# A change to a kernel

A Trainium2 kernel in raw Bass. Each change is traced through the code before it is run; then its result is given, and at the end why.

## The inputs

The reference program's inputs, by name, type and shape:

~~~text
L0_attn_x: float32 [8, 512, 128]
L0_attn_W_qkv: float32 [128, 384]
L0_ffn_gate_weight: float32 [32, 128]
L0_ffn_e_score_correction_bias: float32 [32]
L0_ffn_experts_gate_up: float32 [32, 128, 128]
L0_ffn_experts_down: float32 [32, 128, 64]
L0_ffn_shared_gate_w: float32 [128, 128]
L0_ffn_shared_up_w: float32 [128, 128]
L0_ffn_shared_down_w: float32 [128, 128]
L1_attn_q_w: float32 [128, 128]
L1_attn_q_b: float32 [128]
L1_attn_k_w: float32 [128, 128]
L1_attn_k_b: float32 [128]
L1_attn_v_w: float32 [128, 128]
L1_attn_v_b: float32 [128]
L1_attn_o_w: float32 [128, 128]
L1_attn_o_b: float32 [128]
L1_attn_qn_scale: float32 [128]
L1_attn_kn_scale: float32 [128]
L1_ffn_w_gate: int32 [384, 128]
L1_ffn_w_up: int32 [384, 128]
L1_ffn_w_down: int32 [128, 384]
~~~

## The kernel

This version passes the check below. Parts that the changes do not touch are left out, as marked.

~~~python
import math
from contextlib import ExitStack
import concourse.bass as bass
from concourse import mybir
F32 = mybir.dt.float32
F32R = mybir.dt.float32r
BF16 = mybir.dt.bfloat16
U32 = mybir.dt.uint32
I32 = mybir.dt.int32
ALU = mybir.AluOpType
ACT = mybir.ActivationFunctionType
AX = mybir.AxisListType
P = 128
NB = 8
T = 512
NT = T // P
H = 16
HD = P // H
HG = 4
NG = H // HG
CT = P // HG
PER_O = 2
NO = NG // PER_O
SLOT = CT // PER_O
# ... lines 25 to 30 stand in the diff
UN = 2
NU = NG * NT * (HG // UN)
PSLOTS = 4
NE = NG * NT
E = 32
EI = 64
NPAIR = E // 2
FF = NPAIR + 1
# ... lines 39 to 52 left out
HH = H // 2
# ... lines 54 to 56 left out
STATS_AT = 16
# ... lines 58 to 68 left out
TURNS = [t for n in range(S1_N) for t in [g for g, at in GUEST_AT.items() if at == n] + [n]]
# ... lines 70 to 91 left out
def s1_range(u, second):
    at = lambda k: -(-S1_N * k // (2 * NU))
    return range(at(2 * u + second), at(2 * u + second + 1))
# ... lines 95 to 98 left out
def layernorm_buffers(ctx, nc, name):
    def sb(n, shape):
        return ctx.enter_context(nc.sbuf_tensor(f"{name}_{n}", shape, F32))
    def sem(n):
        return ctx.enter_context(nc.semaphore(f"{name}_{n}"))
    return {"st": sb("st", [P, NT, 6]), "mv": sb("mv", [P, NT, 2]), "ve": sb("ve", [P, NT]),
            "rstd": sb("rstd", [P, NT]), "gate": sb("gate", [P, 1]),
            "dve": sem("ln_dve"), "pool": sem("ln_pool"), "centred": sem("ln_centred"), "x_done": sem("x_done")}
def layernorm_stats(nc, dve, ln, b, y):
    for k in range(NT):
        nc.vector.bn_stats(ln["st"][:, k, :], y[:, k, :]).then_inc(ln["dve"], 1)
    dve.wait_ge(ln["dve"], 2 * NT * b + NT)
    nc.vector.memset(ln["gate"][:, :], 0.0)
    for k in range(NT):
        nc.vector.bn_aggr(ln["mv"][:, k, :], ln["st"][:, k, :]).then_inc(ln["dve"], 1)
def layernorm_apply(nc, dve, g, ln, b, y):
    X = g["X"]
    dve.wait_ge(ln["pool"], 2 * b + 2)
    for k in range(NT):
        ins = nc.vector.tensor_scalar(X[:, b, k, :], y[:, k, :], ln["mv"][:, k, 0:1], ln["rstd"][:, k:k + 1],
                                      ALU.subtract, ALU.mult)
    ins.then_inc(ln["x_done"], 1)
def layernorm_apply_pool(nc, pool, g, ln, b, y, gate=None):
    spread = [P, NT, P]
    pool.wait_ge(ln["pool"], 2 * b + 2)
    nc.gpsimd.tensor_tensor(y[:, :, :], y[:, :, :], ln["mv"][:, :, 0:1].broadcast_to(spread),
                            ALU.subtract).then_inc(ln["centred"], 1)
    pool.wait_ge(ln["centred"], b + 1)
    if gate is not None:
        nc.gpsimd.tensor_tensor(gate[:, :], g["zero"][:, :], g["zero"][:, :], ALU.add)
    nc.gpsimd.tensor_tensor(g["X"][:, b, :, :], y[:, :, :], ln["rstd"][:, :].unsqueeze(2).broadcast_to(spread),
                            ALU.mult).then_inc(ln["x_done"], 1)
def layernorm_pool(nc, pool, g, ln, b):
    pool.wait_ge(ln["dve"], 2 * NT * (b + 1))
# ... lines 133 to 138 stand in the diff
    at = (kt * H + h) * CT + SLOT * (h // HG % PER_O == 0)
    return flat[:, at:at + CT]
def output_parts(ps):
    return ps.rearrange("p (k j q c) -> p k j q c", k=NT, j=HG, q=PER_O)
def outputs_of(att, n):
    size = PER_O * HG * HD
    return att[:, :, n * size:(n + 1) * size].rearrange("p k (q j c) -> p k j q c", q=PER_O, j=HG)
def divide_outputs(nc, att, n, o, rec, done):
    to, spread = outputs_of(att, n), [P, NT, HG, HD]
    for q in range(PER_O):
        ins = nc.vector.tensor_tensor(to[:, :, :, q, :], o[:, :, :, q, 0:HD],
                                      rec[:, :, :, q].unsqueeze(3).broadcast_to(spread), ALU.mult)
    ins.then_inc(done, 1)
def scale_turned(nc, dve, turned, rec, rows, n, ready, value, rec_done, done):
    parts = turned[:, :].rearrange("p (k q c) -> p k q c", q=PER_O, c=SLOT)
    dve.wait_ge(ready, value)
    nc.vector.tensor_scalar_add(rec[:, :, :], parts[:, :, :, HD], RENORM_EPS).then_inc(rec_done, 1)
    dve.wait_ge(rec_done, 3 * n + 1)
    nc.vector.reciprocal(rec[:, :, :], rec[:, :, :]).then_inc(rec_done, 1)
    dve.wait_ge(rec_done, 3 * n + 2)
    nc.vector.tensor_tensor(parts, parts, rec[:, :, :].unsqueeze(3).broadcast_to([P, T // CT, PER_O, SLOT]),
                            ALU.mult).then_inc(rec_done, 1)
    dve.wait_ge(rec_done, 3 * n + 3)
# ... lines 162 to 166 left out
def write_first_pairs(sp, scratch, parts, n, done):
    dst = scratch.rearrange("r p t -> p r t")
    for k in range(2):
        src = parts[:, n, 0:2, :] if n == 0 else parts[:, n, 1 + k:2 + k, :].broadcast_to([P, 2, T])
        sp.dma_start(dst[:, 2 * k:2 * k + 2, :], src).then_inc(done, 16)
def write_last_pairs(sp, scratch, parts, n, done):
    dst = scratch.rearrange("r p t -> p r t")
    sp.dma_start(dst[:, 4:6, :], parts[:, n, 0:3:2, :]).then_inc(done, 16)
# ... lines 175 to 177 left out
def read_pairs(sp, scratch, dst, grp, done, halves=range(2)):
    for i in halves:
        src = bass.AP(tensor=scratch.tensor, offset=(i * HH + 2 * grp) * T, ap=[[H * T, QKR], [1, 2 * T]])
        sp.dma_start(dst[HALF * i:HALF * i + QKR, 2 * grp:2 * grp + 2, :], src).then_inc(done, 16)
def split_in_parts(eng, ops, src, rest, parts, k, split, parts_done, zero=None):
    first, last = (0, 2) if k % 2 == 0 else (2, 0)
    def copy(dst, a):
        if zero is None:
            return ops.tensor_copy(dst, a)
        return ops.tensor_tensor(dst, a, zero, ALU.add)
    copy(parts[:, first, :], src).then_inc(split, 1)
    eng.wait_ge(split, 3 * k + 1)
    ops.tensor_tensor(rest, src, parts[:, first, :], ALU.subtract).then_inc(split, 1)
# ... lines 191 to 193 left out
    ops.tensor_tensor(parts[:, last, :], rest, parts[:, 1, :], ALU.subtract).then_inc(parts_done, 1)
# ... lines 195 to 205 left out
def attention0(outer, nc, g, x_t, w_qkv, select, load_more, more_in, e, m, wide):
    X, ident = g["X"], g["ident"]
    scratch = [[nc.dram_tensor(f"parts_{n}{i}", [PAIRS, P, T], BF16).ap() for i in range(2)] for n in "qk"]
    with ExitStack() as ctx:
        def sb(name, shape, dt=F32):
            return ctx.enter_context(nc.sbuf_tensor("a0_" + name, shape, dt))
        def sem(name):
            return outer.enter_context(nc.semaphore("a0_" + name))
        def at_top(name, shape, at):
            return nc.alloc_sbuf_tensor_at("a0_" + name, shape, F32 if at >= 2 * HH * T * 2 else BF16, offset=wide + at)
# ... lines 216 to 220 left out
        v_size = SLOT + NT * H * CT
        va = [at_top("va0", [P, v_size], 2 * size), sb("va1", [P, v_size])]
        qk, rest = (at_top(name, [P, 2, T], 2 * size + v_size * 4 + i * 2 * T * 4) for i, name in enumerate(("qk", "rest")))
        parts = e["parts0"]
        prob = sb("prob", [P, PSLOTS, UN, T])
        osb = [sb("osb0", [P, T]), e["dsb"]]
# ... lines 227 to 232 stand in the diff
        mparts = sb("mparts", [HH * NT * PARTS, P], BF16)
        identb = sb("identb", [P, P], BF16)
        rec, att, ln = e["rec"], e["y"], e["ln0"]
        ps_s = ctx.enter_context(nc.psum_tensor("a0_ps_s", [P, 2, UN, T], F32))
        ps_f = ctx.enter_context(nc.psum_tensor("a0_ps_f", [P, FB, T], F32))
# ... lines 238 to 244 left out
        stack_in = [sem(f"stack_in{i}") for i in range(NG)]
        first_out = [sem(f"first_out{n}") for n in "qk"]
        first_done, first_high, first_rest, first_mid, first_low = (
            sem("first_" + n) for n in ("done", "high", "rest", "mid", "low"))
        select_in, placed = sem("select_in"), [sem(f"placed{j}") for j in range(PLACED)]
# ... lines 250 to 257 stand in the diff
            return 0 if is_last(b) else BANK[f"o{n}"]
        front = Front(nc, g, m, ps_f[:, 1, :], ps_f[:, 2, :], xt)
        def in_half(i):
            return slice(i * T // 2, (i + 1) * T // 2)
        def turned_max(half_no):
            return ps_f[0:HH * NT * PARTS, BANK[f"max{half_no}"], :].bitcast(BF16)[:, 0:P]
        block = g["block"]
        @block.sync
        def _(sp):
# ... lines 267 to 272 left out
            def first_stacks():
# ... lines 274 to 278 left out
                for grp in range(PLACED * 2 // HG, NG):
                    for n, dst in ((0, qs), (1, ks)):
                        sp.wait_ge(first_out[n], OUT_C // 2)
                        read_pairs(sp, scratch[n][0], dst[0], grp, stack_in[grp])
            def ones_rows(i):
                for half in range(2):
                    src = bass.AP(tensor=g["fill"].tensor, offset=0, ap=[[0, PARTS], [1, HH * T]])
                    sp.dma_start(ks[i][HALF * half + QKR:HALF * half + MXR, :, :], src).then_inc(fill_in, 16)
            def stack(b, p, grp, before=False):
                if before:
                    sp.wait_ge(s2_done, NU * (b - 2) + (grp + 1) * (NU // NG) + S2_C)
                for n, dst in ((0, qs), (1, ks)):
                    read_pairs(sp, scratch[n][p], dst[p], grp, stack_in[grp])
# ... lines 292 to 296 left out
            def step(b, p, qk_on, fore, back):
# ... lines 298 to 321 left out
            sp.dma_start(X[:, :, :, :], g["x"].rearrange("b (k p) d -> p b k d", p=P)).then_inc(x_in, 16)
# ... lines 323 to 328 left out
            with sp.Fori(0, (NB - 2) // 2) as i:
                step(2 * i, 0, True, True, True)
                step(2 * i + 1, 1, True, True, True)
            step(NB - 2, 0, False, True, True)
            step(NB - 1, 1, False, False, True)
# ... lines 334 to 336 left out
        def _(act):
            def take(dst, src, ready, value, done):
                act.wait_ge(ready, value)
                nc.scalar.activation(dst, src, ACT.Copy).then_inc(done, 1)
# ... lines 341 to 346 left out
            def take_o(b, n):
                act.wait_ge(ot_done, NO * b + n - 1 + OT_C)
                take(osb[n][:, :], ps_o[:, :], pv_done, NE * b + PER_O * NT * (n + 1) + PV_C, o_taken)
# ... lines 350 to 353 left out
            def units(b, p, u0, u1, qk_on, fore, back, tail):
                for u in range(u0, u1):
# ... lines 356 to 361 left out
                    for second in range(2):
                        if second and u % 16 == 1 and (back if u > 16 else tail):
# ... lines 364 to 377 left out
            act.sem_inc(exp_done, EXP_C)
            act.sem_inc(o_taken, O_C)
            act.wait_ge(g["consts"], 3)
            nc.scalar.activation(prob[:, 0, 0, 0:1], g["zero"][:, :], ACT.Exp)
# ... lines 382 to 399 left out
        def _(pe):
            pe.sem_inc(s2_done, S2_C)
            pe.sem_inc(pv_done, PV_C)
            pe.sem_inc(ot_done, OT_C)
            def warm_up(count):
                columns = identb[:, :].unsqueeze(1).broadcast_to([P, NT, P])
# ... lines 406 to 431 left out
            def free_bank(b, t):
# ... lines 433 to 444 left out
                else:
                    pe.wait_ge(att_done, NO * (b - 1) + (int(t[1]) + 1) % NO + ATT_C)
            def take_turn(b, p, t, qk_on, fore, back, tail):
# ... lines 448 to 468 left out
                elif t == "o1":
                    if tail:
                        free_bank(b, t)
                        turn_o(b - 2, NO - 1)
                elif back:
                    if is_last(b - 1):
                        pe.wait_ge(max_done, S1_N * NB)
                        pe.wait_ge(mt_copied, 2 * NB)
                        pe.wait_ge(att_done, NO * (b - 1) + int(t[1]) + ATT_C)
# ... lines 478 to 492 left out
            def pv(b, p, e):
# ... lines 494 to 496 left out
                if e % (PER_O * NT) == 0:
                    pe.wait_ge(o_taken, NO * b + grp // PER_O + O_C)
# ... lines 499 to 504 left out
            def turn_o(b, n):
                pe.wait_ge(o_taken, NO * b + n + 1 + O_C)
# ... lines 507 to 509 left out
                mm.then_inc(ot_done, 1)
            def units(b, p, u0, u1, qk_on, fore, back, tail):
                for u in range(u0, u1):
                    if back:
                        s2(b, p, u)
                    for second in range(2):
                        if second and u % 2 and (back if u > 1 else tail):
# ... lines 517 to 520 left out
                        for t in turns_of(u, second):
                            take_turn(b + 1, 1 - p, t, qk_on, fore, back, tail)
                    if not back and 2 * u >= LATE:
                        warm_up(WARM[2])
                    if is_last(b):
                        if u == X_AT0[0]:
                            pe.wait_ge(max_done, S1_N * NB)
                            pe.wait_ge(mt_copied, 2 * NB)
                            pe.wait_ge(att_done, NO * b + ATT_C)
                        if u == X_AT0[NB - 2]:
                            pe.wait_ge(ln["x_done"], NB)
# ... lines 532 to 537 left out
            pe.sem_inc(q_done, 1)
            pe.sem_inc(k_done, 1)
            pe.sem_inc(stack_in[0], 64)
# ... lines 541 to 551 left out
                    mm.then_inc(first_done, 1)
            pe.wait_ge(g["consts_in"], 16)
            pe.wait_ge(cleared, 5)
            walk(pe, units)
            pv(NB - 1, 1, NE - 1)
        @block.vector
# ... lines 558 to 563 stand in the diff
            for i in range(2):
                nc.vector.memset(v_tiles(va[i])[:, :, :, HD + 1:CT], 0.0)
                nc.vector.memset(va[i][:, 0:SLOT], 0.0).then_inc(cleared, 1)
                nc.vector.memset(v_tiles(va[i])[:, :, :, HD:HD + 1], 1.0).then_inc(cleared, 1)
            def reduce_max(b, n, bank):
                h, qt = s1_place(n)
# ... lines 570 to 573 left out
                nc.vector.tensor_reduce(nmax[:, half_no, h % 2, col:col + 1], ps_f[:, bank, :], AX.X, ALU.max,
                                        negate=True).then_inc(max_done, 1)
            def divide(b, n):
                o = output_parts(ps_f[:, out_bank(b, n), :])
                dve.wait_ge(ot_done, NO * b + n + 1 + OT_C)
                dve.wait_ge(att_done, NO * b + n + ATT_C)
                if n == 0:
                    dve.wait_ge(ln["x_done"], b + 1)
# ... lines 582 to 590 stand in the diff
                        for t in turns_of(u, second):
                            if back and t == "o0":
# ... lines 593 to 600 stand in the diff
                        front.vector(dve, u)
            for n in range(2):
                for i in range(2):
                    dve.wait_ge(first_high, 2 * n + i + 1)
                    nc.vector.tensor_tensor(rest[:, n, in_half(i)], ps_s[:, n, i, 0:T // 2],
                                            parts[:, n, 2 * n, in_half(i)], ALU.subtract).then_inc(first_rest, 1)
                for i in range(2):
                    dve.wait_ge(first_mid, 2 * n + i + 1)
                    nc.vector.tensor_tensor(parts[:, n, 2 - 2 * n, in_half(i)], rest[:, n, in_half(i)],
                                            parts[:, n, 1, in_half(i)], ALU.subtract).then_inc(first_low, 1)
            dve.sem_inc(q_taken, 1)
            dve.sem_inc(k_taken, 1)
            dve.wait_ge(first_done, 4 + 2)
            nc.vector.tensor_copy(ks[0][0:HALF + QKR, 0, :], ps_s[0:HALF + QKR, 1, 0, :]).then_inc(placed[0], 1)
            walk(dve, units)
        @block.gpsimd
        def _(pool):
            pool.sem_inc(parts_done, 2 + PARTS_C)
# ... lines 619 to 624 stand in the diff
                zero = g["zero"][:, :].unsqueeze(2).broadcast_to(list(mrest.shape))
                pool.wait_ge(mt_done, k)
                pool.wait_ge(max_done, S1_N * b + S1_N // 2 * (half_no + 1))
                nc.gpsimd.tensor_tensor(msplit[:, :, 0, :], src, zero, ALU.add).then_inc(mt_chain, 1)
                pool.wait_ge(mt_chain, 3 * k + 1)
                nc.gpsimd.tensor_tensor(mrest[:, :, :], src, msplit[:, :, 0, :], ALU.subtract).then_inc(mt_chain, 1)
                pool.wait_ge(mt_chain, 3 * k + 2)
                nc.gpsimd.tensor_tensor(msplit[:, :, 1, :], mrest[:, :, :], zero, ALU.add).then_inc(mt_chain, 1)
                pool.wait_ge(mt_chain, 3 * k + 3)
                nc.gpsimd.tensor_tensor(msplit[:, :, 2, :], mrest[:, :, :], msplit[:, :, 1, :],
                                        ALU.subtract).then_inc(mt_parts, 1)
# ... lines 636 to 641 stand in the diff
                    pool.wait_ge(first_out[1], OUT_C // 2)
                pool.wait_ge(parts_out, OUT_C * b + OUT_C)
                pool.wait_ge((q_taken, k_taken)[n], b + 1)
                split_in_parts(pool, nc.gpsimd, qk[:, n, :], rest[:, n, :], parts[:, n, :, :], 2 * b + n, split,
                               parts_done, g["zero"][:, :].broadcast_to([P, T]))
            def units(b, p, u0, u1, qk_on, fore, back, tail):
                if u0 == 0 and back:
                    split_max(b, 1)
                if u0 == 0 and is_first(b):
# ... lines 651 to 658 stand in the diff
                if u1 == NU and fore:
                    if isinstance(b, int) and b == NB - 2:
                        pool.wait_ge(ln["x_done"], NB - 1)
                        front.split_weight(pool, 1)
                        front.split_weight(pool, 2)
                    split_max(b + 1, 0)
# ... lines 665 to 672 left out
    return FirstOutput(nc, g, e, m, o_taken, osb[1], rec, att, ln, ot_done, rec_done, att_done, sum_done)
# ... lines 674 to 678 left out
class Front:
    def __init__(self, nc, g, m, ps_x, ps_l, xt):
        self.nc, self.g, self.m, self.ps_x, self.ps_l, self.xt = nc, g, m, ps_x, ps_l, xt
    def tensor(self, pe, u):
# ... lines 683 to 692 left out
        if u in X_AT0:
# ... lines 694 to 696 left out
            for k in range(NT):
                mm = nc.tensor.transpose(self.ps_x[:, k * P:(k + 1) * P], g["X"][:, b, k, :], g["ident"][:, :])
# ... lines 699 to 714 left out
    def vector(self, dve, u):
# ... lines 716 to 724 left out
        if u in X_AT0:
# ... lines 726 to 733 left out
            else:
# ... lines 735 to 737 left out
                nc.vector.tensor_tensor(m["xl"][:, b, :], self.ps_x, m["xh"][:, b, :],
                                        ALU.subtract).then_inc(m["x_free"], 1)
# ... lines 740 to 747 left out
        for k, at in enumerate(NEXT_ROUTE_AT):
            if u == at:
# ... lines 750 to 752 left out
    def gpsimd(self, pool):
        nc, m = self.nc, self.m
        for i, b in enumerate(X_POOL):
            xt = self.xt[b % 2][:, :]
            pool.wait_ge(m["x_copied"], b + 1)
            nc.gpsimd.tensor_tensor(m["xh"][:, b, :], xt, self.g["zero"][:, :].broadcast_to([P, T]),
                                    ALU.add).then_inc(m["x_split"], 1)
            pool.wait_ge(m["x_split"], 2 * i + 1)
            nc.gpsimd.tensor_tensor(m["xl"][:, b, :], xt, m["xh"][:, b, :], ALU.subtract).then_inc(m["x_split"], 1)
    def split_weight(self, pool, k):
        nc, m, n = self.nc, self.m, k // 2
        raw, hi, lo = (m[name][n][:, :, :] for name in ("raw", "hi", "lo"))
        if k % 2 == 0:
            zero = self.g["zero"][:, :].unsqueeze(2).broadcast_to([P, FF, P])
            pool.wait_ge(m["w_in"][n], 16)
            nc.gpsimd.tensor_tensor(hi, raw, zero, ALU.add).then_inc(m["w_split"], 1)
        else:
            pool.wait_ge(m["w_split"], k)
            nc.gpsimd.tensor_tensor(lo, raw, hi, ALU.subtract).then_inc(m["w_split"], 1)
# ... lines 772 to 777 left out
class FirstOutput:
    def __init__(self, nc, g, e, m, o_taken, osb, rec, att, ln, ot_done, rec_done, att_done, sum_done):
        self.o_taken = o_taken
        self.nc, self.g, self.e, self.m, self.osb, self.rec, self.att, self.ln = nc, g, e, m, osb, rec, att, ln
        self.ot_done, self.rec_done, self.att_done, self.sum_done = ot_done, rec_done, att_done, sum_done
        self.X = g["X"][:, NB - 1, :, :]
    def tensor_first(self, pe, ps, j):
        if j == 0:
            pe.wait_ge(self.o_taken, NO * NB + 1)
# ... lines 787 to 791 left out
            mm.then_inc(self.ot_done, 1)
    def tensor(self, pe, ps, j):
        nc, m = self.nc, self.m
        if j == 5:
            pe.wait_ge(self.ln["x_done"], NB + 1)
            pe.wait_ge(self.att_done, NO * NB + 1)
            for k in range(NT):
                mm = nc.tensor.transpose(ps[:, k * P:(k + 1) * P], self.X[:, k, :], self.g["ident"][:, :])
# ... lines 800 to 809 left out
    def sync(self, sp):
        sp.wait_ge(self.o_taken, NO * NB + 1)
# ... lines 812 to 817 left out
    def vector(self, dve, ps, j):
        nc, e, m, rec, att = self.nc, self.e, self.m, self.rec, self.att
        last = NO * NB - 1
        if j == 0:
            o = output_parts(ps)
            dve.wait_ge(self.ot_done, last + 1 + 2)
            dve.wait_ge(self.att_done, last + 1)
            nc.vector.reciprocal(rec[:, :, :, :], o[:, :, :, :, HD]).then_inc(self.rec_done, 1)
            dve.wait_ge(self.rec_done, last + 1)
            divide_outputs(nc, att, NO - 1, o, rec, self.att_done)
        if j == 2:
            dve.wait_ge(self.sum_done, NB)
            layernorm_stats(nc, dve, self.ln, NB - 1, att)
# ... lines 831 to 834 left out
        if j == 7:
            dve.wait_ge(m["x_hi"], NB - len(X_POOL))
            nc.vector.tensor_tensor(m["xl"][:, NB - 1, :], ps, m["xh"][:, NB - 1, :],
                                    ALU.subtract).then_inc(m["x_free"], 1)
    def gpsimd(self, pool, j):
        if j == 1:
            pool.wait_ge(self.att_done, NO * NB + 1)
            self.nc.gpsimd.tensor_tensor(self.att[:, :, :], self.att[:, :, :], self.X, ALU.add).then_inc(self.sum_done, 1)
        if j == 3:
            layernorm_pool(self.nc, pool, self.g, self.ln, NB - 1)
            layernorm_apply_pool(self.nc, pool, self.g, self.ln, NB - 1, self.att)
def attention1_early(ctx, nc, first, wide):
    def sem(name):
        return ctx.enter_context(nc.semaphore("a1_" + name))
    e, place = {}, first
    for name, shape, dt in (("xb", [P, NT, P], F32), ("xr", [P, NT, P], F32), ("ms", [P, NT], F32), ("rr", [P, NT], F32),
                            ("xrh", [P, T], F32R), ("xrl", [P, T], F32R), ("turned", [P, 2, T], F32),
                            ("qk", [P, 2, T], F32), ("parts", [P, 2, PARTS, T], BF16)):
# ... lines 853 to 857 left out
    for name, shape, dt in (("wh", [P, 2, P], F32R), ("wl", [P, 2, P], F32R), ("xt0", [P, T], F32),
                            ("rest", [P, T], F32)):
# ... lines 860 to 863 left out
    e["rec"] = ctx.enter_context(nc.sbuf_tensor("a0_rec", [P, NT, HG, PER_O], F32))
# ... lines 865 to 867 left out
    e["scratch"] = [[nc.dram_tensor(f"parts1_{n}{i}", [PAIRS, P, T], BF16).ap() for i in range(2)] for n in "qk"]
# ... lines 869 to 879 left out
def rotary_product(nc, turned, ps, bias, cos, sin, third):
    if third == 0:
        return nc.vector.scalar_tensor_tensor(turned[:, 0, :], ps, bias, cos[:, :], ALU.add, ALU.mult)
    to, src = ((0, HALF), (HALF, 0))[third - 1]
# ... lines 884 to 889 left out
class Head:
# ... lines 891 to 893 left out
    def tensor(self, pe, k):
        nc, g, e = self.nc, self.g, self.e
        f_done, f_taken, dst = e["f_done"], e["f_taken"], self.ps_t
# ... lines 897 to 902 left out
        if k in HEAD_QK:
# ... lines 904 to 910 left out
            nc.tensor.matmul(dst, e["wh"][:, i, :], e["xrl"][:, :], start=False, stop=True).then_inc(f_done, 1)
# ... lines 912 to 914 left out
                mm = nc.tensor.transpose(dst[:, kt * P:(kt + 1) * P], g["X"][:, 0, kt, :], g["ident"][:, :])
# ... lines 916 to 932 left out
    def vector_first(self, dve, k):
        nc, e, c = self.nc, self.e, self.c
        turned = e["turned"]
        if k == HEAD_TURN + 2:
            dve.wait_ge(e["xrh_done"], 1)
            nc.vector.tensor_tensor(e["xrl"][:, :], self.ps_t, e["xrh"][:, :], ALU.subtract).then_inc(e["f_taken"], 1)
        for n in range(2):
# ... lines 940 to 948 left out
            if k == HEAD_SUM[n]:
                dve.wait_ge(e["f_taken"], n + 2)
                nc.vector.tensor_tensor(e["qk"][:, n, :], turned[:, 0, :], turned[:, 1, :],
                                        ALU.add).then_inc(e["rope_done"], 1)
            if k == HEAD_PARTS[n]:
# ... lines 954 to 956 left out
                nc.vector.tensor_tensor(e["rest"][:, :], e["qk"][:, n, :], e["parts"][:, n, hi, :],
                                        ALU.subtract).then_inc(e["head"][n], 1)
            if k == HEAD_PARTS[n] + 2:
                dve.wait_ge(e["head"][n], 3)
                nc.vector.tensor_tensor(e["parts"][:, n, lo, :], e["rest"][:, :], e["parts"][:, n, 1, :],
                                        ALU.subtract).then_inc(e["parts_done"], 1)
    def vector(self, dve, k):
        nc, e, x0 = self.nc, self.e, self.g["X"][:, 0, :, :]
        x_step = e["x_step"]
        if k == HEAD_RMS:
            nc.vector.tensor_tensor(e["xr"][:, :, :], x0, x0, ALU.mult).then_inc(x_step, 2)
        if k == HEAD_RMS + 1:
            dve.wait_ge(x_step, 2)
            nc.vector.tensor_reduce(e["ms"][:, :], e["xr"][:, :, :], AX.X, ALU.add).then_inc(x_step, 1)
            dve.wait_ge(x_step, 3)
            nc.vector.tensor_scalar(e["ms"][:, :], e["ms"][:, :], 1.0 / P, RMS_EPS, ALU.mult,
                                    ALU.add).then_inc(x_step, 1)
        if k == HEAD_SCALE:
            dve.wait_ge(e["x_pow"], 1)
            nc.vector.tensor_tensor(e["xr"][:, :, :], x0, e["rr"][:, :].unsqueeze(2).broadcast_to([P, NT, P]),
                                    ALU.mult).then_inc(e["xr_done"], 1)
        if k == NEXT_RMS:
            nc.vector.tensor_copy(e["xb"][:, :, :], self.g["X"][:, 1, :, :]).then_inc(x_step, 1)
            dve.wait_ge(x_step, 5)
            nc.vector.tensor_tensor(e["xr"][:, :, :], e["xb"][:, :, :], e["xb"][:, :, :], ALU.mult).then_inc(x_step, 1)
        if k == NEXT_RMS + 2:
            dve.wait_ge(x_step, 6)
            nc.vector.tensor_reduce(e["ms"][:, :], e["xr"][:, :, :], AX.X, ALU.add).then_inc(x_step, 1)
            dve.wait_ge(x_step, 7)
            nc.vector.tensor_scalar(e["ms"][:, :], e["ms"][:, :], 1.0 / P, RMS_EPS, ALU.mult,
                                    ALU.add).then_inc(x_step, 1)
        if k == NEXT_SCALE:
            dve.wait_ge(e["x_pow"], 2)
            nc.vector.tensor_tensor(e["xr"][:, :, :], e["xb"][:, :, :],
                                    e["rr"][:, :].unsqueeze(2).broadcast_to([P, NT, P]),
                                    ALU.mult).then_inc(e["xr_done"], 1)
    def weights(self, dve, j):
        nc, e, c = self.nc, self.e, self.c
        w, w_scaled = c["w"], e["w_scaled"]
        if j == HEAD_W:
            for n in range(2):
                nc.vector.tensor_scalar(w[:, n, :], w[:, n, :],
                                        c["norm_scale"][:, n:n + 1], None, ALU.mult).then_inc(w_scaled, 1)
# ... lines 1000 to 1002 left out
        if j == HEAD_W + 2:
            dve.wait_ge(w_scaled, 3)
            nc.vector.tensor_tensor(e["wl"][:, :, :], w[:, 0:2, :], e["wh"][:, :, :],
                                    ALU.subtract).then_inc(w_scaled, 1)
    def gpsimd(self, pool, k):
        nc, e = self.nc, self.e
        if k in (HEAD_POW, NEXT_POW):
            pool.wait_ge(e["x_step"], 4 if k == HEAD_POW else 8)
            nc.gpsimd.tensor_tensor(e["rr"][:, :], e["ms"][:, :], self.g["neg_half"][:, :],
                                    ALU.pow).then_inc(e["x_pow"], 1)
# ... lines 1013 to 1018 left out
def read_weights(sp, m, row, j):
    for i in range(2):
        src = m["r"]["weights"][bass.ds(row + i, 1), :].broadcast_to([EI, T])
        sp.dma_start(m["cw"][i * EI:(i + 1) * EI, cw_slot(j), :], src).then_inc(m["cw_in"][j % RC], 16)
# ... lines 1023 to 1029 left out
        for n, dst in enumerate(dsts):
            read_pairs(sp, e["scratch"][n][p], dst, grp, e["stack_in"][p][grp])
def attention1(ctx, nc, g, c, e, xh, xl, ff):
    X, ident = g["X"], g["ident"]
    with ExitStack() as inner:
        def sb(name, shape, dt=F32):
            return ctx.enter_context(nc.sbuf_tensor("a1_" + name, shape, dt))
        def sem(name):
            return ctx.enter_context(nc.semaphore("a1_" + name))
# ... lines 1039 to 1050 left out
        att = sb("att", [P, NT, P])
        ln = layernorm_buffers(ctx, nc, "a1")
        ps_s = inner.enter_context(nc.psum_tensor("a1_ps_s", [P, 2, UN, T], F32))
        ps_f = inner.enter_context(nc.psum_tensor("a1_ps_f", [P, 2, T], F32))
        ps_o = inner.enter_context(nc.psum_tensor("a1_ps_o", [P, T], F32))
        ps_t = inner.enter_context(nc.psum_tensor("a1_ps_t", [P, NT, P], F32))
# ... lines 1057 to 1063 left out
        o_taken, rec_done, att_done, sum_done = (
            sem(n) for n in ("o_taken", "rec_done", "att_done", "sum_done"))
# ... lines 1066 to 1070 left out
        def _(sp):
            def step(b, p, qk_on, front):
# ... lines 1073 to 1078 left out
            for src, ints, _, _ in ff["weights"]:
                sp.dma_start(ints[:, :, :], src).then_inc(ff["in"], 16)
# ... lines 1081 to 1086 left out
        def _(act):
# ... lines 1088 to 1097 left out
            act.sem_inc(exp_done, EXP_C)
            walk(act, units, LOOP_U1, False)
        @block.tensor
        def _(pe):
            pe.sem_inc(s2_done, S2_C)
            pe.sem_inc(pv_done, PV_C)
# ... lines 1104 to 1109 left out
            def front_use(b, p, k, v_too):
# ... lines 1111 to 1118 left out
                if k < 2:
                    src = (xb, xr)[k]
                    for kt in range(NT):
                        mm = nc.tensor.transpose(ps_f[:, k, kt * P:(kt + 1) * P], src[:, kt, :], g["ident"][:, :])
                else:
                    dst = ps_f[:, k % 2, :]
# ... lines 1125 to 1139 left out
            def pv(b, p, e):
# ... lines 1141 to 1143 left out
                if e % (PER_O * NT) == 0:
                    pe.wait_ge(o_taken, NO * b + grp // PER_O + O_C)
# ... lines 1146 to 1156 left out
            def project(b, n):
                pe.wait_ge(att_done, NO * b + n + 1 + ATT_C)
# ... lines 1159 to 1193 left out
        def _(dve):
            dve.sem_inc(y_taken, Y_C)
            dve.sem_inc(x_parted, XP_C)
            dve.sem_inc(o_taken, O_C)
            dve.sem_inc(att_done, ATT_C)
            def rms(b):
                c = 4 * b
                if not isinstance(b, int):
                    dve.wait_ge(e["ln"]["x_done"], NB + 1)
                nc.vector.tensor_copy(xb[:, :, :], X[:, b, :, :]).then_inc(x_step, 1)
                dve.wait_ge(x_step, c + 1)
                nc.vector.tensor_tensor(xr[:, :, :], xb[:, :, :], xb[:, :, :], ALU.mult).then_inc(x_step, 1)
                dve.wait_ge(x_step, c + 2)
                nc.vector.tensor_reduce(ms[:, :], xr[:, :, :], AX.X, ALU.add).then_inc(x_step, 1)
                dve.wait_ge(x_step, c + 3)
                nc.vector.tensor_scalar(ms[:, :], ms[:, :], 1.0 / P, RMS_EPS, ALU.mult, ALU.add).then_inc(x_step, 1)
            def scale_x(b):
                dve.wait_ge(x_pow, b + 1)
                nc.vector.tensor_tensor(xr[:, :, :], xb[:, :, :],
                                        rr[:, :].unsqueeze(2).broadcast_to([P, NT, P]), ALU.mult).then_inc(xr_done, 1)
            def take_front(b, p, k):
# ... lines 1215 to 1218 left out
                if k == 1:
                    nc.vector.tensor_copy(xrh[:, :], ps_f[:, k, :]).then_inc(xrh_done, 1)
                    dve.wait_ge(xrh_done, b + 1)
                    nc.vector.tensor_tensor(xrl[:, :], ps_f[:, k, :], xrh[:, :], ALU.subtract).then_inc(f_taken, 1)
# ... lines 1223 to 1228 left out
                nc.vector.tensor_tensor(qk[:, n, :], turned[:, 0, :], turned[:, 1, :], ALU.add).then_inc(rope_done, 1)
            def take_v(b, p):
# ... lines 1231 to 1235 left out
                nc.vector.tensor_tensor(v_tiles(va[p])[:, :, :, 0:HD],
                                        ps_f[:, 1, :].rearrange("p (k h d) -> p k h d", k=NT, h=H),
                                        vb[:, :].rearrange("p (h d) -> p h d", h=H).unsqueeze(1).broadcast_to(
                                            [P, NT, H, HD]), ALU.add).then_inc(v_taken, 1)
            def turn_out(b, n):
                dve.wait_ge(att_done, NO * b + n + ATT_C)
                dve.wait_ge(pv_done, NE * b + PER_O * NT * (n + 1) + PV_C)
                nc.vector.transpose(turned_o[:, :], ps_o[:, :]).then_inc(o_taken, 1)
# ... lines 1244 to 1246 left out
            def add_x(b):
                dve.wait_ge(y_done, b + 1)
                nc.vector.tensor_tensor(att[:, :, :], ps_t[:, :, :],
                                        ob[:, :].unsqueeze(1).broadcast_to([P, NT, P]), ALU.add).then_inc(y_taken, 1)
                dve.wait_ge(y_taken, b + 1 + Y_C)
                nc.vector.tensor_tensor(att[:, :, :], att[:, :, :], X[:, b, :, :], ALU.add).then_inc(sum_done, 1)
                dve.wait_ge(sum_done, b + 1)
                layernorm_stats(nc, dve, ln, b, att)
            def norm(b):
                layernorm_apply(nc, dve, g, ln, b, att)
                dve.wait_ge(ln["x_done"], b + 1)
                nc.vector.memset(ln["gate"][:, :], 0.0)
                nc.vector.tensor_copy(xn[:, :, :], X[:, b, :, :]).then_inc(xn_done, 1)
            def part_x(b):
                src = ps_t[:, :, :].rearrange("p k d -> p (k d)")
                dve.wait_ge(x_turned, b + 1)
                nc.vector.memset(ln["gate"][:, :], 0.0)
                nc.vector.tensor_copy(xh[:, b, :], src).then_inc(x_hi, 1)
                dve.wait_ge(x_hi, b + 1)
                nc.vector.tensor_tensor(xl[:, b, :], src, xh[:, b, :], ALU.subtract).then_inc(x_parted, 1)
# ... lines 1267 to 1309 left out
                nc.gpsimd.tensor_tensor(rr[:, :], ms[:, :], g["neg_half"][:, :], ALU.pow).then_inc(x_pow, 1)
# ... lines 1311 to 1329 left out
class LastOutput:
# ... lines 1331 to 1333 left out
        self.nc, self.g, self.w, self.ob, self.rec, self.att, self.att_rows, self.ln = nc, g, w, ob, rec, att, att_rows, ln
        self.xh, self.xl, self.rec_done, self.att_done = xh, xl, rec_done, att_done
        self.y_done, self.y_taken, self.sum_done, self.x_turned, self.x_hi, self.x_parted = (
            y_done, y_taken, sum_done, x_turned, x_hi, x_parted)
        self.X, self.table = g["X"][:, NB - 1, :, :], table
# ... lines 1339 to 1361 left out
    def vector(self, dve, ps, k):
        nc, g, ln, att = self.nc, self.g, self.ln, self.att
# ... lines 1364 to 1384 left out
    def sb(name, shape):
        return ctx.enter_context(nc.sbuf_tensor("g_" + name, shape, F32))
    def sem(name):
        return ctx.enter_context(nc.semaphore(name))
    return {"X": sb("X", [P, NB, NT, P]), "ident": sb("ident", [P, P]), "eps": sb("eps", [P, NT]),
            "neg_half": sb("neg_half", [P, NT]), "zero": sb("zero", [P, 1]), "x": x, "fill": fill, "ident_in": ident_in,
            "x_in": sem("x_in"), "x_out": sem("x_out"), "consts_in": sem("consts_in"), "consts": sem("consts")}
# ... lines 1392 to 1402 left out
def router_buffers(ctx, nc, g):
    def sb(name, shape, dt=F32):
        return ctx.enter_context(nc.sbuf_tensor("r_" + name, shape, dt))
# ... lines 1406 to 1409 left out
    r["weights"] = nc.dram_tensor("r_weights", [NB * E, T], F32).ap()
# ... lines 1411 to 1470 left out
def feed_forward(nc, g, name, n_un, xh, xl, wg, wu, wd, m, first, after):
    with ExitStack() as ctx:
        def sb(n, shape, dt=F32):
            return ctx.enter_context(nc.sbuf_tensor(f"{name}_{n}", shape, dt))
        def sem(n):
            return ctx.enter_context(nc.semaphore(f"{name}_{n}"))
        X, routed = g["X"], m["r"]
# ... lines 1478 to 1490 left out
        ln = after[0]["ln"] if after else layernorm_buffers(ctx, nc, name)
# ... lines 1492 to 1518 left out
        def at(b, j, delay=0):
# ... lines 1520 to 1578 left out
        def _(pe):
# ... lines 1580 to 1625 left out
            def step(b, j):
# ... lines 1627 to 1642 left out
        def _(act):
# ... lines 1644 to 1660 left out
            def step(b, j):
# ... lines 1662 to 1684 left out
        def _(dve):
# ... lines 1686 to 1688 left out
            dve.sem_inc(ln["x_done"], 1)
# ... lines 1690 to 1712 left out
            def step(b, j):
# ... lines 1714 to 1756 left out
        def _(pool):
# ... lines 1758 to 1763 left out
            def step(b, j):
# ... lines 1765 to 1782 left out
def last_stage(nc, g, last, prepared, xh, xl, wg, wu, wd, out):
    with ExitStack() as ctx:
        def sb(n, shape, dt=F32):
            return ctx.enter_context(nc.sbuf_tensor("ff_" + n, shape, dt))
        def sem(n):
            return ctx.enter_context(nc.semaphore("ff_" + n))
        X = g["X"]
# ... lines 1790 to 1796 left out
        ln = layernorm_buffers(ctx, nc, "ff")
# ... lines 1798 to 1913 left out
                    ins = nc.vector.tensor_scalar(X[:, b, k, :], tiles(b)[:, k, :], ln_last["mv"][:, k, 0:1],
                                                  ln_last["rstd"][:, k:k + 1], ALU.subtract, ALU.mult)
# ... lines 1916 to 1964 left out
def program(nc, ident, fill, x, x_t, w_qkv, select, gate_t, bias, wg, wu, wd, w1, b1, v_b, o_b, qn, kn, cos, sin,
            fg, fu, fd, out):
    with ExitStack() as ctx:
# ... lines 1968 to 1977 left out
            def sb(name, shape, dt=F32, ctx=part):
                return ctx.enter_context(nc.sbuf_tensor(name, shape, dt))
            def sem(name):
                return part.enter_context(nc.semaphore("moe_" + name))
# ... lines 1982 to 2018 left out
        with ExitStack() as part:
            def sb(name, shape, dt=F32):
                return part.enter_context(nc.sbuf_tensor(name, shape, dt))
            shape = [P, NH3, P]
# ... lines 2023 to 2028 left out
def layouts(i):
# ... lines 2030 to 2036 left out
    dims, at = np.divmod(np.arange(P), H)
# ... lines 2038 to 2093 left out
~~~

## The check

Each version is built for the chip and then run in the instruction-level simulator with its race detector on. The run must end, and the outputs must be finite and agree with the reference within bounds. A version can fail by a data race, a semaphore race, a deadlock, NaN or inf, wrong values, a read of memory that it has not written, or a refusal by the build. The simulator fills memory that was never written with NaN and refuses most reads of bytes that still belong to an earlier tile.

## Change 1, to the kernel above

~~~diff
--- before.py
+++ after.py
@@ -25,6 +25,8 @@
 PARTS = 3
 PAIRS = 6
 QKR = PAIRS * HD
+LEVELS = 7
+NORM_STEPS = 2 * LEVELS + 4
 MXR = QKR + PARTS
 HALF = P // 2
 PAIR_DIMS = HD // 2
@@ -133,6 +135,14 @@
     nc.gpsimd.tensor_tensor(ln["ve"][:, :], ln["mv"][:, :, 1], g["eps"][:, :], ALU.add).then_inc(ln["pool"], 1)
     pool.wait_ge(ln["pool"], 2 * b + 1)
     nc.gpsimd.tensor_tensor(ln["rstd"][:, :], ln["ve"][:, :], g["neg_half"][:, :], ALU.pow).then_inc(ln["pool"], 1)
+def sum_columns(pool, ops, src, half, to, step, at):
+    width = src.shape[2] // 2
+    ops.tensor_tensor(half[:, :, 0:width], src[:, :, 0:width], src[:, :, width:2 * width], ALU.add).then_inc(step, 1)
+    for k in range(1, LEVELS):
+        width //= 2
+        dst = half[:, :, 0:width] if width > 1 else to.unsqueeze(2)
+        pool.wait_ge(step, at + k)
+        ops.tensor_tensor(dst, half[:, :, 0:width], half[:, :, width:2 * width], ALU.add).then_inc(step, 1)
 def v_tiles(flat):
     return flat[:, SLOT:].rearrange("p (k h c) -> p k h c", k=NT, h=H)
 def v_of_head(flat, kt, h):
@@ -227,6 +237,8 @@
         sel = prob[:, PSLOTS - 1, :, :].rearrange("p i t -> p (i t)").bitcast(BF16)[:, 0:2 * PARTS * PLACED * (HALF + QKR)]
         sel = sel.rearrange("p (n a j m) -> p n a j m", n=2, a=PARTS, j=PLACED)
         pool_gate = sb("pool_gate", [P, 1])
+        squares, half_sums, sums, share = sb("squares", [P, NT, P]), sb("half_sums", [P, NT, P // 2]), sb("sums", [P, NT]), sb(
+            "share", [P, NT])
         nmax = sb("nmax", [P, 2, 2, HH * NT // 2])
         mrest = sb("mrest", [P, 2, HH * NT // 2])
         msplit = sb("msplit", [P, 2, PARTS, HH * NT // 2], BF16)
@@ -250,8 +262,8 @@
         s1_done, max_done = sem("s1_done"), sem("max_done")
         mt_done, mt_chain, mt_parts, mt_copied = (sem(f"mt_{n}") for n in ("done", "chain", "parts", "copied"))
         s2_done, exp_done, pv_done = sem("s2_done"), sem("exp_done"), sem("pv_done")
-        o_taken, ot_done, rec_done, att_done, sum_done = (
-            sem(n) for n in ("o_taken", "ot_done", "rec_done", "att_done", "sum_done"))
+        o_taken, ot_done, rec_done, att_done, sum_done, norm_step = (
+            sem(n) for n in ("o_taken", "ot_done", "rec_done", "att_done", "sum_done", "norm_step"))
         S2_C, EXP_C, PV_C, O_C, OT_C, ATT_C = NU, 2, PSLOTS // 2, 1, 2, 1
         PARTS_C, OUT_C, MAX_C, MP_C = 2, 6 * 16, 2 * 16, 2
         def out_bank(b, n):
@@ -558,6 +570,8 @@
         def _(dve):
             dve.sem_inc(max_in, MAX_C)
             dve.sem_inc(ln["x_done"], 1)
+            dve.sem_inc(ln["dve"], 2 * NT * (NB - 1))
+            dve.sem_inc(ln["centred"], NB - 1)
             dve.sem_inc(att_done, ATT_C)
             dve.wait_ge(g["consts_in"], 16)
             nc.vector.tensor_copy(identb[:, :], ident[:, :]).then_inc(cleared, 1)
@@ -582,9 +596,6 @@
                 nc.vector.reciprocal(rec[:, :, :, :], o[:, :, :, :, HD]).then_inc(rec_done, 1)
                 dve.wait_ge(rec_done, NO * b + n + 1)
                 divide_outputs(nc, att, n, o, rec, att_done)
-            def stats(b):
-                dve.wait_ge(sum_done, b + 1)
-                layernorm_stats(nc, dve, ln, b, att)
             def units(b, p, u0, u1, qk_on, fore, back, tail):
                 for u in range(u0, u1):
                     for second in range(2):
@@ -593,8 +604,6 @@
                                 divide(b, 0)
                             if tail and t == "o1":
                                 divide(b - 1, 1)
-                            if tail and t == STATS_AT:
-                                stats(b - 1)
                             if isinstance(t, int) and (back if t < LATE else fore):
                                 reduce_max(*score_of(t, b), BANK[t])
                     if is_last(b):
@@ -619,6 +628,7 @@
             pool.sem_inc(parts_out, 2 * OUT_C)
             pool.sem_inc(split, 6)
             pool.sem_inc(mt_parts, MP_C)
+            nc.gpsimd.memset(share[:, :], 1.0 / P)
             def split_max(b, half_no):
                 k = 2 * b + half_no
                 src = nmax[:, half_no, :, :]
@@ -636,6 +646,29 @@
             def add_x(b):
                 pool.wait_ge(att_done, NO * (b + 1) + ATT_C)
                 nc.gpsimd.tensor_tensor(att[:, :, :], att[:, :, :], X[:, b, :, :], ALU.add).then_inc(sum_done, 1)
+            def normalise(b):
+                at, spread, mean, var, rstd = NORM_STEPS * b, [P, NT, P], ln["mv"][:, :, 0], ln["mv"][:, :, 1], ln["rstd"]
+                pool.wait_ge(sum_done, b + 1)
+                sum_columns(pool, nc.gpsimd, att, half_sums, sums[:, :], norm_step, at)
+                pool.wait_ge(norm_step, at + LEVELS)
+                nc.gpsimd.tensor_tensor(mean, sums[:, :], share[:, :], ALU.mult).then_inc(norm_step, 1)
+                pool.wait_ge(norm_step, at + LEVELS + 1)
+                nc.gpsimd.tensor_tensor(att[:, :, :], att[:, :, :], ln["mv"][:, :, 0:1].broadcast_to(spread),
+                                        ALU.subtract).then_inc(norm_step, 1)
+                pool.wait_ge(norm_step, at + LEVELS + 2)
+                nc.gpsimd.tensor_tensor(squares[:, :, :], att[:, :, :], att[:, :, :], ALU.mult).then_inc(norm_step, 1)
+                pool.wait_ge(norm_step, at + LEVELS + 3)
+                sum_columns(pool, nc.gpsimd, squares, half_sums, sums[:, :], norm_step, at + LEVELS + 3)
+                pool.wait_ge(norm_step, at + 2 * LEVELS + 3)
+                nc.gpsimd.tensor_tensor(var, sums[:, :], share[:, :], ALU.mult).then_inc(norm_step, 1)
+                pool.wait_ge(norm_step, at + NORM_STEPS)
+                nc.gpsimd.tensor_tensor(ln["ve"][:, :], var, g["eps"][:, :], ALU.add).then_inc(ln["pool"], 1)
+                pool.wait_ge(ln["pool"], 2 * b + 1)
+                nc.gpsimd.tensor_tensor(rstd[:, :], ln["ve"][:, :], g["neg_half"][:, :], ALU.pow).then_inc(ln["pool"], 1)
+                pool.wait_ge(ln["pool"], 2 * b + 2)
+                nc.gpsimd.tensor_tensor(pool_gate[:, :], g["zero"][:, :], g["zero"][:, :], ALU.add)
+                nc.gpsimd.tensor_tensor(X[:, b, :, :], att[:, :, :], rstd[:, :].unsqueeze(2).broadcast_to(spread),
+                                        ALU.mult).then_inc(ln["x_done"], 1)
             def split_qk(b, n):
                 if isinstance(b, int) and b == 1:
                     pool.wait_ge(first_out[0], OUT_C // 2)
@@ -651,8 +684,7 @@
                     front.split_weight(pool, 0)
                 if u0 == 0 and tail:
                     add_x(b - 1)
-                    layernorm_pool(nc, pool, g, ln, b - 1)
-                    layernorm_apply_pool(nc, pool, g, ln, b - 1, att, pool_gate)
+                    normalise(b - 1)
                 if u1 == NU and qk_on:
                     split_qk(b + 2, 0)
                     split_qk(b + 2, 1)
~~~

### Trace

1. The hunks in order.
- Constants: `LEVELS = 7`, `NORM_STEPS = 2 * LEVELS + 4` = 18.
- `sum_columns`: a new halving tree over the last axis.
- SBUF: `squares` (2048 B a partition), `half_sums` (1024 B), `sums` and `share` (16 B each).
- Semaphores: one more, `norm_step`.
- DVE prologue: `ln["dve"]` gets 2*4*7 = 56, `ln["centred"]` gets 7.
- DVE: `stats` and its call at `STATS_AT` are removed.
- Pool prologue: `memset(share, 1/P)` with no increment.
- Pool: `normalise(b)` is added and replaces `layernorm_pool` and `layernorm_apply_pool` in `units`.

2. Does the tree reach one column with seven increments? `width = src.shape[2] // 2` is 64, so the first add writes `half[:, :, 0:64]` from columns 0:64 and 64:128. The loop k = 1..6 gives widths 32, 16, 8, 4, 2, 1. At k = 3 the width is 8 and it reads 0:8 and 8:16, both written at k = 2. At k = 6 the width is 1 and `dst` is `to.unsqueeze(2)`, shape [P, 4, 1], against operands [P, 4, 1]. That makes 1 + 6 = 7 increments. In-place outputs name exactly the elements of in0; in1 is disjoint. The shapes close.

3. Semaphore arithmetic of `normalise`, with b = 0 so at = 0. The first tree waits for k = 1..6 and ends at 7. `wait_ge(norm_step, at + LEVELS)` is 7; the mean makes 8. Wait 8, subtract makes 9. Wait 9, squares make 10. Wait 10, the second tree starts at 10, waits 11..16 and ends at 17. Wait `2 * LEVELS + 3` = 17, the variance makes 18. Wait 18, then `ve`. For b = 3 at is 54 and the last value 72; for b = 6 at is 108 and the end 126. Each call ends where the next begins, and only Pool increments `norm_step`.

4. Which b reach `normalise`? The call stands under `u0 == 0 and tail` with `b - 1`, beside the existing `add_x(b - 1)`. The final block NB - 1 is handled by `FirstOutput.gpsimd`, whose `sum_done` wait of `NB` = 8 needs seven earlier increments. So b is 0..6.

5. Do the old routines still meet their counts for block 7? `layernorm_stats` with b = 7 waits for 2*4*7 + 4 = 60, which is the 56 from the prologue plus four `bn_stats`. `layernorm_pool` waits for 64, after four `bn_aggr`. Then `ln["pool"]`: seven calls of two make 14, and the old code waits for 15 and 16. `ln["centred"]` waits for 8 = 7 + 1. The values 60, 64 and 8 need all of the listed increments, so neither a partial set nor an early one meets them. `x_done` starts at 1 and gains one per block, so `divide` waiting for b + 1 still sees block b - 1.

6. `share` is written by a Pool memset without a semaphore. Could the mean read it stale? The Trainium skill's GPSIMD page says Pool instructions do not order the eight cores against each other, while core k owns partitions 16k to 16k+15 of each elementwise instruction. Writer and reader use the same partitions. Between them stand `add_x`, whose `sum_done` is awaited, and seven awaited steps. Each core starts the next instruction after its share of the one before, so completion of those on all cores covers the memset. No stale read follows.

7. Hazards on the reused buffers. `half_sums` is rewritten by the second tree after a wait for 10, past the first tree's last read at 7. `sums` is rewritten at step 17, after the mean read it at 8. The next block rewrites `squares` and `half_sums` after step 18 of the last. `rstd` is rewritten in block b + 1 after eighteen awaited Pool steps that follow the multiply reading it. `att` subtracted in place has been read by the first tree, awaited at 7; squares wait for the subtract at 9.

8. `att` against DVE: `divide(b, 0)` waits for `x_done` >= b + 1, which the last multiply of `normalise(b - 1)` raises, so DVE cannot overwrite `att` early. `divide` for n = 1 follows n = 0 through `att_done`. The output multiply waits for `ln["pool"]` at 2b + 2, has the `pool_gate` instruction before it, and reads `rstd` after the power completes.

9. `mv` now has two writers, Pool in blocks 0..6 and DVE in block 7. DVE's `bn_aggr` follows `wait_ge(sum_done, NB)`, raised by a Pool add that follows all reads of `mv` in `normalise(6)`, each awaited before the power. Pool then waits for 64. Ordered both ways.

10. The removed block took with it `dve.wait_ge(sum_done, b + 1)` and the waits inside `layernorm_stats`. Does another DVE access rely on them? `divide` carries its own `ot_done`, `att_done` and `x_done` waits. `reduce_max` overwrites `nmax`, which `split_max` reads; its waits lie in left-out lines 570 to 573, so nothing printed shows a loss. Deadlock: Pool now waits on DVE only through `att_done`, which `divide(b - 1, 1)` raises without Pool's `normalise(b - 1)`. There is no new cycle.

11. Operands: `tensor_tensor` with add, subtract, mult and pow on fp32 SBUF already runs on Pool, and no PSUM operand is added. `att` and `squares` are indexed with three axes, as `src.shape[2]` needs. Writers precede readers for `sums`, `squares` and every column of `half_sums`.

12. Numerics: mean as sum times 1/128, centring, then mean of squares plus eps to the power -0.5. This is the population variance that the old path used, in fp32. A sum of squares is not negative, so the power stays finite.

13. Space: 2048 + 1024 + 32 = 3104 B per partition are added while the stage already holds large buffers. The total cannot be formed from the printed lines, so this stays the residual risk, with the hidden waits of `reduce_max`.

14. No fault follows from the printed code. The riskiest new access is the unsignalled `share`, closed by the awaited `sum_done` and `norm_step` values behind it. Next is `mv` shared by Pool and DVE, closed by `dve.wait_ge(self.sum_done, NB)`. The forecast is a pass.

Verdict before the run: it passes the check (chance of passing: 80 in 100).

### Result

The version passed the check. It also gave the right result on a Trainium2 chip.

## Why change 1 passed

A near version deadlocked:

~~~text
DeadlockException: Deadlock detected!
simulate(): machine quiescent with 22 timeline(s) still parked — deadlock:
  core 0 I-4636: parked on SemWait { wait: SyncWait { sync_type: semaphore, id: 206, ant_name: Some("moe_prod_done"), wait_mode: sem_ge_imm, wait_value: Some(13), wait_reg: None }, receive_overhead_ns: 0 }
  core 0 I-5081: parked on SemWait { wait: SyncWait { sync_type: semaphore, id: 209, ant_name: Some("moe_hl_done"), wait_mode: sem_ge_imm, wait_value: Some(8), wait_reg: None }, receive_overhead_ns: 29 }
[cut]
~~~

From that version to this one:

~~~diff
--- before.py
+++ after.py
@@ -572,4 +572,5 @@
             dve.sem_inc(ln["x_done"], 1)
             dve.sem_inc(ln["dve"], 2 * NT * (NB - 1))
+            dve.sem_inc(ln["centred"], NB - 1)
             dve.sem_inc(att_done, ATT_C)
             dve.wait_ge(g["consts_in"], 16)
~~~

The place most easily broken is the final block. The change moves blocks 0 to 6 to `normalise`, which never touches `ln["centred"]`, yet `FirstOutput.gpsimd` still calls `layernorm_apply_pool` with `NB - 1` = 7. That routine increments `ln["centred"]` once and then executes `pool.wait_ge(ln["centred"], b + 1)`, which asks for 8. In the earlier kernel seven calls, one per block, had raised it to 7. Here `dve.sem_inc(ln["centred"], NB - 1)` supplies the 7, so the one subtract reaches exactly 8. `ln["dve"]` is made up in the same way: 56, then 60 and 64.

The near version differs only in lacking the `ln["centred"]` line. Its semaphore stops at 1, Pool never issues the last multiply, and `x_done` stays at 8 while `FirstOutput.tensor` waits for `NB + 1` = 9. The printed message names only `moe_prod_done` and `moe_hl_done`; that these waits are downstream of the Pool wait is likely, since the other entries are cut. The single differing line fixes the source. The deciding rule, that a wait needs increments amounting to its full value, comes from the code's counts. The near version on a chip: not run.

The trace in hindsight. Step 5 decided it: `ln["centred"]` reaches 8 = 7 + 1, and 60, 64, 15 and 16 recount.

Two false statements. Step 4 says "`FirstOutput.gpsimd`, whose `sum_done` wait of `NB`"; the wait `dve.wait_ge(self.sum_done, NB)` is in `FirstOutput.vector`, and `gpsimd` only increments `sum_done`. Step 10 says "Pool now waits on DVE only through `att_done`"; `split_max` also waits on `max_done`, which DVE's `tensor_reduce` raises.

Step 10 rested on left-out waits of `reduce_max`, step 12 on an unprinted definition of `bn_aggr`, and step 13 could not total the space. The build, the simulator pass and the correct chip result settle these for the tested run. The trace's counts of 7 increments a tree, 18 a block and 126 in all, and the 3104 B, are right.

To carry over. When most calls of a routine with absolute semaphore thresholds are replaced but one late call remains, list every semaphore it waits on and check that each missing increment is supplied, not only the most visible one.
